# A change to a kernel

A Trainium2 kernel in raw Bass. Each change is traced through the code before it is run; then its result is given, and at the end why.

## The inputs

From the reference program:

~~~python
kernel_name = 'mk_flamingo_gated_d1_seqx_r2_5f55a1'
~~~

The reference program's inputs, by name, type and shape:

~~~text
x: float32 [8, 512, 512]
ctx_1024: float32 [8, 512, 512]
g_xattn: float32 [1]
g_ffn: float32 [1]
L0_xattn_wqg: float32 [512]
L0_xattn_bqg: float32 [512]
L0_xattn_wkg: float32 [512]
L0_xattn_bkg: float32 [512]
L0_xattn_wvg: float32 [512]
L0_xattn_bvg: float32 [512]
L0_xattn_wql: float32 [512]
L0_xattn_bql: float32 [512]
L0_xattn_wkl: float32 [512]
L0_xattn_bkl: float32 [512]
L0_xattn_wvl: float32 [512]
L0_xattn_bvl: float32 [512]
L0_xattn_wp: float32 [512]
L0_xattn_bp: float32 [512]
L0_ffn_w1: float32 [2048, 512]
L0_ffn_b1: float32 [2048]
L0_ffn_w2: float32 [512, 2048]
L0_ffn_b2: float32 [512]
~~~

## The kernel

This version passes the check below. Parts that the changes do not touch are left out, as marked.

~~~python
from contextlib import ExitStack
import concourse.bass as bass
from concourse import mybir
P = 128
F32 = mybir.dt.float32
BF16 = mybir.dt.bfloat16
F16 = mybir.dt.float16
I16 = mybir.dt.int16
ALU = mybir.AluOpType
ACT = mybir.ActivationFunctionType
AX = mybir.AxisListType
EPS = 1e-5
QP = 127.0
MIN_RANGE = 1e-6
MAGIC = 12582912.0
def gated_xattn_ffn(nc, x, ctx, ctxT, gates, cols, turned, b2, rows, blocks, w1T, w2T, out):
    B, N, D = x.shape
    HID = w1T.shape[1]
    NH = D // P
    NT = N // P
    KH = HID // P
    T = B * NT
    SCALE = float(D) ** -0.5
    PIECES = 8
    PW = NH * HID // PIECES
    SLOTS = 3
    CH = 4
    CW = KH // CH * N
    SPILLED = B - SLOTS
    MAXIMA = B * CH - 2 + 2 * KH // CH
    PAIR = 2 * P + 1
    PLAIN = 2
    HK = KH // 2
    HN = N // 2
# ... lines 35 to 40 left out
    spill = nc.dram_tensor("spilled_hidden", (SPILLED * CH, P, CW), F32, kind="Internal").ap()
    with ExitStack() as es:
        def sb(name, shape, dt):
            return es.enter_context(nc.sbuf_tensor(name, shape, dt))
        def sem(name):
            return es.enter_context(nc.semaphore(name))
        X = sb("X", [P, B, NT, D], F32)
# ... lines 48 to 54 left out
        def part(n):
            taken[0] += n
            assert taken[0] <= 528
            return small[:, taken[0] - n:taken[0]]
# ... lines 59 to 65 left out
        half, ve2, sums, nmean, ssq, mxd, rstd, recs = (part(T) for _ in range(8))
        b2t = small[:, 0:D]
# ... lines 68 to 76 left out
        def cut(n):
            place[0] += n
            assert place[0] <= 2 * CH * CW
            return flat[:, place[0] - n:place[0]]
# ... lines 81 to 83 left out
        RUNS = NT * NH // 2 - 1
# ... lines 85 to 112 left out
        B11, B12, B21, B22 = (w2v[:, HK * r:HK * r + HK, HN * c:HN * c + HN] for r in range(2) for c in range(2))
        T1, T2, T3, T4 = B12, blocks_w[:, 0], blocks_w[:, 2], blocks_w[:, 1]
        hq16 = w1q[:, :].bitcast(I16).rearrange("p (c k n) -> p c k n", c=CH, n=N)
        WQ, BQ, WV, BV = \
            [[colv[:, (4 * g + c) * NH:(4 * g + c + 1) * NH] for g in range(2)] for c in range(4)]
        WP = colv[:, 8 * NH:9 * NH]
        B1 = colv[:, 9 * NH:9 * NH + KH]
        PS = es.enter_context(nc.psum_tensor("PS", [P, 8, 512], F32))
# ... lines 121 to 127 left out
        OUT_BANK = [0, 1, 6, 7]
        def spread(bank):
            return PS[:, bank, 0:P]
        H_BANK = [0, 1, 2, 3, 6, 7]
        def hidden_bank(s, h):
            return H_BANK[(KH * s + h) % len(H_BANK)]
# ... lines 134 to 171 left out
        h_done, gelu_done, hm_done = (sem(n) for n in ("h_done", "gelu_done", "hm_done"))
# ... lines 173 to 175 left out
        b2_done, xb_done, hy_done, hq_done = (sem(n) for n in ("b2_done", "xb_done", "hy_done", "hq_done"))
        hq_used = [sem(f"hq_used{c}") for c in range(CH - 1)]
        product_done = sem("product_done")
        hq_half = sem("hq_half")
        weight_sums, t1_done, multiplied, added = (sem(n) for n in ("weight_sums", "t1_done", "multiplied", "added"))
        a11_done, a12_done, a22_done, s1_done, s2_done, s3_done, s4_done = (sem(n) for n in
            ("a11_done", "a12_done", "a22_done", "s1_done", "s2_done", "s3_done", "s4_done"))
        out_done, stored = sem("out_done"), sem("stored")
        def keys(b, i, a, h):
            return k_sb[b % 2][:, i, a, h * (P + 1):h * (P + 1) + P]
        def key_tile(b, i):
            k = k_sb[b % 2][:, i]
            return bass.AP(tensor=k.tensor, offset=k.offset, ap=[k.ap[0], [PAIR, NH // 2], [P + 1, 2], [1, P]])
        def key_loads(b):
            return 48 * (b // 2) + 48
        def loads(b):
            return 16 * (b // 2) + 16
        def wait(eng, semaphore, n):
            if n > 0:
                eng.wait_ge(semaphore, n)
        def groups(eng, body):
            for g in range(B):
                body(g, g % SLOTS, g // SLOTS, g == B - 1)
        def positions(eng, body):
            for p in range(B):
                body(p, (p + SPILLED) % B, (p + SPILLED) % SLOTS, p // SLOTS, p % 2)
        def place_of(p):
            return (p + SPILLED) % B, (p + SPILLED) % SLOTS
        def numbers(p, rows, k):
            y = ring16[:, place_of(p)[1] * CH + 2 * k:place_of(p)[1] * CH + 2 * k + 2, 0:CW]
            return y.rearrange("p c (k n) -> p c k n", n=N)[:, :, :, HN * rows:HN * rows + HN]
        def own(p, c):
            return blocks_r[:, place_of(p)[1] * CH + c, CW:2 * CW].rearrange("p (k n) -> p k n", n=HN)
        def split(operand):
            return operand.rearrange("p (c k) n -> p c k n", c=2)
        def A11(p):
            return own(p, 0)
        def S1(p):
            return own(p, 1)
        def S2(p):
            return own(p, 2)
        def A12(p):
            return own(p, 3)
        def S4(p):
            return blocks_h[:, 0]
        def S3(p):
            return blocks_h[:, 1 + 2 * (p % 2)]
        def A22(p):
            return blocks_h[:, 2]
        LAST_BANK = {0: 0, 1: 2, 2: 7}
        def bank_of(p, n):
            return LAST_BANK[n] if p == B - 1 else (3 * (p - PLAIN) + n) % 8
        def sums_of(p, n):
            if (p, n) == (B - 1, 0):
                return PS[:, 0:2, 0:HN]
            return PS[:, bank_of(p, n), :].rearrange("p (j n) -> p j n", j=2)
        def order(p):
            first = [(p, 1), (p, 5)] + ([(p - 1, 4)] if p > PLAIN else []) + [(p, 6), (p, 2)]
            return first + ([(p, 3), (p, 7)] if p < B - 1 else [(p, 7), (p, 3), (p, 4)])
        TURN = {product: n + 1 for n, product in enumerate(m for p in range(PLAIN, B) for m in order(p))}
        def count(p):
            return p - PLAIN + 1
        block = es.enter_context(nc.Block())
        @block.sync
        def _(sp):
            def load_x(b):
                sp.dma_start(X[:, b, :, :], x_v[b]).then_inc(x_in[b], 16)
            def load_k(b):
                wait(sp, ks_step, 3 * (b - 1))
                wait(sp, g_done, b - 1)
                k, c = k_flat[b % 2], ctx_v[b].rearrange("p i d -> p (i d)")
                sp.dma_start(k[:, P + 1:P + 1 + RUNS * PAIR].rearrange("p (r e) -> p r e", e=PAIR)[:, :, 0:2 * P],
                             c[:, P:P + RUNS * 2 * P].rearrange("p (r e) -> p r e", e=2 * P)).then_inc(k_in[b % 2], 16)
                sp.dma_start(keys(b, 0, 0, 0), c[:, 0:P]).then_inc(k_in[b % 2], 16)
                sp.dma_start(keys(b, NT - 1, NH // 2 - 1, 1), c[:, NT * D - P:NT * D]).then_inc(k_in[b % 2], 16)
            def load_cT(b):
                wait(sp, o_done, 4 * (b - 1))
                sp.dma_start(cT_sb[b % 2], ctxT[b]).then_inc(cT_in[b % 2], 16)
            def load_w1(k):
                sp.dma_start(w_stage.rearrange("p (k a n) -> p k a n", k=NH, n=PW)[:, k], w1_v[:, k]).then_inc(w1_in[k], 16)
            def load_w2(q):
                if q < PIECES - 1:
                    sp.wait_ge(w1q_done, q + 1)
                else:
                    sp.wait_ge(w1v_done, 1)
                sp.dma_start(w_stage[:, bass.ds(q * PW, PW)].rearrange("p (k n) -> p k n", n=D),
                             w2_v[q]).then_inc(w2_in[2 * q // PIECES], 16)
# ... lines 263 to 285 left out
            for g in range(SPILLED):
                for c in range(CH):
                    sp.wait_ge(gelu_done, KH * g + (c + 1) * KH // CH + len(H_BANK))
                    sp.dma_start(spill[g * CH + c], ring[:, (g % SLOTS) * CH + c, :]).then_inc(spilled[g % SLOTS], 16)
            for p in range(B):
                g = (p - 1 + SPILLED) % B
                if p > PLAIN:
                    sp.wait_ge(added, TURN[p - 1, 4])
                    sp.dma_start(out_v[g], X[:, g, :, :]).then_inc(stored, 16)
                if p + SLOTS < B:
                    for c in range(CH):
                        if p < PLAIN:
                            sp.wait_ge(hq_done, KH * p + (c + 1) * KH // CH)
                        elif c == 0:
                            sp.wait_ge(s2_done, count(p))
                            sp.wait_ge(s3_done, count(p))
                            sp.wait_ge(multiplied, TURN[p, 1])
                        elif c == 1:
                            sp.wait_ge(multiplied, TURN[p, 5])
                        elif c == 2:
                            sp.wait_ge(a22_done, count(p))
                            sp.wait_ge(s4_done, count(p))
                            sp.wait_ge(multiplied, TURN[p, 6])
                        else:
                            sp.wait_ge(multiplied, TURN[p, 2])
                        if p == 0 and c == 0:
                            for n in range(SLOTS):
                                sp.wait_ge(spilled[n], 16 * CH * len(range(n, SPILLED, SLOTS)) + 1)
                        sp.dma_start(ring[:, place_of(p)[1] * CH + c, :],
                                     spill[place_of(p + SLOTS)[0] * CH + c]).then_inc(back_in[place_of(p)[1]][c], 16)
                if 1 <= p <= PLAIN:
                    sp.wait_ge(out_done, NT * (p + 2))
                    sp.dma_start(out_v[g], X[:, g, :, :]).then_inc(stored, 16)
            g = place_of(B - 1)[0]
            sp.wait_ge(added, TURN[B - 1, 7])
            sp.dma_start(out_v[g, :, 2:4, HN:D], X[:, g, 2:4, HN:D]).then_inc(stored, 16)
            sp.wait_ge(added, TURN[B - 1, 3])
            sp.dma_start(out_v[g, :, 0:2, :], X[:, g, 0:2, :]).then_inc(stored, 16)
            for j in range(2):
                sp.wait_ge(added, TURN[B - 1, 4] + j)
                sp.dma_start(out_v[g, :, 2 + j, 0:HN], X[:, g, 2 + j, 0:HN]).then_inc(stored, 16)
            sp.wait_ge(stored, 16 * (B - 1 + 4))
        @block.gpsimd
        def _(pool):
            for semaphore in [xqT_done, hm_done, product_done] + spilled + hq_used + [a for c in back_in for a in c]:
                pool.sem_inc(semaphore, 1)
            nc.gpsimd.memset(ident[:, :], 0.0).then_inc(zeroed, 1)
            nc.gpsimd.memset(half[:, :], -0.5).then_inc(consts, 1)
            nc.gpsimd.memset(sel, 0.0).then_inc(zeroed, 1)
            nc.gpsimd.memset(first_row, 0.0).then_inc(zeroed, 1)
# ... lines 336 to 346 left out
            def rstd_x(b):
                pool.wait_ge(aggr_done, 4 * b + 4)
                wait(pool, q_done, 4 * b)
                nc.gpsimd.tensor_scalar(ve1[:, :], mv[:, :, 1], EPS, 1.0, ALU.add, ALU.mult).then_inc(ln_step, 1)
                nc.gpsimd.tensor_scalar(nmean1[:, :], mv[:, :, 0], -1.0, 1.0, ALU.mult, ALU.mult).then_inc(ln_step, 1)
                pool.wait_ge(ln_step, 3 * b + 2)
                nc.gpsimd.tensor_tensor(rstd1[:, :], ve1[:, :], half[:, 0:NT], ALU.pow).then_inc(ln_step, 1)
                pool.wait_ge(ln_step, 3 * b + 3)
                nc.gpsimd.tensor_tensor(nmr1[:, :], nmean1[:, :], rstd1[:, :], ALU.mult).then_inc(nmr_done, 1)
            def key_sum(b):
                pool.wait_ge(k_in[b % 2], key_loads(b))
                wait(pool, sk_done, b)
                total = ksum.rearrange("p (a h) e -> p a h e", a=2)
                nc.gpsimd.tensor_tensor(total, key_tile(b, 0), key_tile(b, 1), ALU.add).then_inc(ks_step, 1)
                for i in range(2, NT):
                    pool.wait_ge(ks_step, 3 * b + i - 1)
                    nc.gpsimd.tensor_tensor(total, total, key_tile(b, i), ALU.add).then_inc(ks_step, 1)
            def key_rows(b):
                pool.wait_ge(kc_done, b - 1)
                nc.gpsimd.tensor_tensor(Rh[0:64, :], Rh[0:64, :], rowc[0:64, :], ALU.mult).then_inc(rh_done, 1)
            def weighted(b):
                pool.wait_ge(rz_done, b + 1)
                nc.gpsimd.tensor_tensor(rw[:, :], rZ[:, :], wp2[:, :], ALU.mult).then_inc(rw_done, 1)
                pool.wait_ge(rw_done, b + 1)
                for j in range(2 * NH):
                    nc.gpsimd.tensor_scalar(E_sb[:, j, :], E_sb[:, j, :], rw[:, j:j + 1], 1.0,
                                            ALU.mult, ALU.mult).then_inc(en_done, 1)
# ... lines 374 to 384 left out
            def quantise_w1(q):
                pool.wait_ge(w1_step, 4 * NH + 4)
                w = w_stage[:, q * PW:q * PW + PW]
                nc.gpsimd.tensor_scalar(w, w, ISW1, MAGIC, ALU.mult, ALU.add).then_inc(w1y_done, 1)
                pool.wait_ge(w1y_done, q + 1)
                nc.gpsimd.tensor_scalar(w1q[:, q * PW:q * PW + PW], w, -MAGIC, 1.0, ALU.add, ALU.mult).then_inc(w1q_done, 1)
# ... lines 391 to 421 left out
            pool.wait_ge(xs_step, 4)
            nc.gpsimd.tensor_tensor(XROOT, XALL, half[:, 0:1], ALU.pow).then_inc(xs_pow, 1)
            pool.wait_ge(w2_step, 8)
            pool.wait_ge(mxd_done, B)
            for n, q in enumerate(range(CH)):
                w = w_stage[:, q * CW:(q + 1) * CW]
                nc.gpsimd.tensor_scalar(w, w, ISW2, MAGIC, ALU.mult, ALU.add).then_inc(w2y_done, 1)
                pool.wait_ge(w2y_done, n + 1)
                nc.gpsimd.tensor_scalar(w2q[:, q * CW:(q + 1) * CW], w, -MAGIC, 1.0,
                                        ALU.add, ALU.mult).then_inc(w2q_done, 1)
            pool.wait_ge(w2q_done, CH)
            pool.wait_ge(h_done, KH * (B - 2))
            nc.gpsimd.tensor_tensor(T3, B22, B12, ALU.subtract).then_inc(weight_sums, 1)
            pool.wait_ge(weight_sums, 1)
            pool.wait_ge(h_done, KH * (B - 1))
            nc.gpsimd.tensor_tensor(T2, T3, B11, ALU.add).then_inc(weight_sums, 1)
            pool.wait_ge(weight_sums, 2)
            pool.wait_ge(h_done, KH * B)
            nc.gpsimd.tensor_tensor(T4, B21, T2, ALU.subtract).then_inc(weight_sums, 1)
            def add_bias(p):
                for n in range(2):
                    xg = X[:, place_of(p)[0], 2 * n:2 * n + 2, :]
                    nc.gpsimd.tensor_tensor(xg, xg, b2t.rearrange("p (i d) -> p i d", i=1).to_broadcast([P, 2, D]),
                                            ALU.add).then_inc(xb_done, 1)
            def plain_a12(p):
                pool.wait_ge(hy_done, KH * p + KH)
                nc.gpsimd.tensor_copy(split(A12(p)), numbers(p, 0, 1)).then_inc(a12_done, 1)
            def plain_a22(p):
                if p == PLAIN:
                    pool.wait_ge(hq_used[2], PLAIN + 1)
                else:
                    pool.wait_ge(multiplied, TURN[p - 1, 4])
                nc.gpsimd.tensor_copy(split(A22(p)), numbers(p, 1, 1)).then_inc(a22_done, 1)
            pool.wait_ge(b2_done, 1)
            for p in range(PLAIN):
                add_bias(p)
            add_bias(PLAIN)
            for p in range(PLAIN, B):
                plain_a12(p)
                if p + 1 < B:
                    add_bias(p + 1)
                plain_a22(p)
        @block.scalar
        def _(act):
            act.dma_start(row_vectors, rows).then_inc(rows_in, 16)
            act.dma_start(colv[:, :], cols).then_inc(cols_in, 16)
            act.dma_start(tg[:, :], gates.to_broadcast([P, 2])).then_inc(gates_in, 16)
            act.dma_start(acol[:, :], turned).then_inc(blocks_in, 16)
            act.dma_start(rowc[0:64, :], blocks).then_inc(blocks_in, 16)
# ... lines 471 to 489 left out
            def weights_out(b):
                act.wait_ge(t_done, b + 1)
                wait(act, c_done, b)
                for g in range(2):
                    nc.scalar.activation(Tn_sb[:, NH * g:NH * g + NH, :], psT[:, NH * g:NH * g + NH, :],
                                         ACT.Copy).then_inc(tn_done, 1)
            def key_copy(b):
                act.wait_ge(sk_done, b + 1)
                act.wait_ge(r_done, b)
                nc.scalar.activation(Rh[0:64, :], psK, ACT.Identity, scale=1.0, bias=acol[0:64, 64:65]).then_inc(kc_done, 1)
            def left_rows(b):
                act.wait_ge(aT_done, b + 1)
                wait(act, r_done, b)
                nc.scalar.activation(L_sb[0:64, :], psA, ACT.Copy).then_inc(L_done, 1)
            def local_out(b):
                wait(act, o_done, 4 * (b - 1))
                for h in range(NH):
                    nc.scalar.activation(M_sb[b % 2][:, h, :], psT[:, NH + h, :], ACT.Copy,
                                         scale=WV[1][:, h:h + 1]).then_inc(tl_done, 1)
            def normalise(b):
                act.wait_ge(nmr_done, b + 1)
                wait(act, g_done, b - 1)
                for i in range(NT if b > 1 else 2):
                    nc.scalar.activation(q_sb[b % 2][:, i].rearrange("p h d -> p (h d)"), X[:, b, i, :], ACT.Identity,
                                         scale=rstd1[:, i:i + 1], bias=nmr1[:, i:i + 1]).then_inc(q_done, 1)
            def exponentials(b):
                wait(act, t_done, b)
                wait(act, rz_done, b)
                for j in range(2 * NH):
                    act.wait_ge(s_done, 8 * b + j + 1)
                    nc.scalar.activation(E_sb[:, j, :], S_sb[:, j, :], ACT.Exp, scale=-1.0, bias=nb[:, j:j + 1],
                                         accum_out=Z[:, j:j + 1]).then_inc(exp_done, 1)
            def quantise_last_w1():
                act.wait_ge(w1_step, 4 * NH + 4)
                w = w_stage[:, (PIECES - 1) * PW:PIECES * PW]
                nc.scalar.activation(w, w, ACT.Copy, scale=ISW1, bias=MAGIC).then_inc(w1a_step, 1)
                act.wait_ge(w1a_step, 1)
                nc.scalar.activation(w1q[:, (PIECES - 1) * PW:PIECES * PW], w, ACT.Copy, scale=1.0,
                                     bias=-MAGIC).then_inc(w1v_done, 1)
# ... lines 529 to 569 left out
            act.wait_ge(scales, 1)
            def group(g, s, turn, last):
                act.wait_ge(spilled[s], 16 * CH * turn + 1)
                for h in range(KH):
                    c = h // (KH // CH)
                    if h == 0:
                        act.wait_ge(hm_done, turn * (CH * SLOTS) + 1)
                    if g == 1 and h == KH // 2:
                        act.wait_ge(xT_done, 3)
                    if g == 2 and h % (KH // CH) == 0:
                        act.wait_ge(w2q_done, c + 1)
                    act.wait_ge(h_done, KH * g + h + 1)
                    nc.scalar.activation(ring[:, s * CH + c, (h % CH) * N:(h % CH + 1) * N], PS[:, hidden_bank(s, h), :], ACT.Gelu,
                                         scale=SC1, bias=bias1[:, h:h + 1]).then_inc(gelu_done, 1)
            groups(act, group)
            act.wait_ge(h_done, KH * B)
            act.dma_start(b2t, b2.to_broadcast([P, D])).then_inc(b2_in, 16)
            act.wait_ge(hscale, 1)
            for k in range(2 * KH // CH):
                c, n = k // (KH // CH), k % (KH // CH)
                a = N // 2 if k == 0 else 0
                nc.scalar.activation(hq16[:, c, n, a:N], ring[:, (SPILLED % SLOTS) * CH + c, n * N + a:(n + 1) * N],
                                     ACT.Copy, scale=ISH).then_inc(hy_done, 1)
            def chunk(s, turn, c):
                act.wait_ge(back_in[s][c], 16 * turn + 1)
                nc.scalar.activation(ring16[:, s * CH + c, 0:CW], ring[:, s * CH + c, :], ACT.Copy,
                                     scale=ISH).then_inc(hy_done, KH // CH)
            def position(p, g, s, turn, par):
                for c in range(2 if p == 0 else 1, CH):
                    chunk(s, turn, c)
                if p < B - 1:
                    n = (s + 1) % SLOTS
                    chunk(n, turn + (1 if n == SPILLED % SLOTS else 0), 0)
            positions(act, position)
        @block.vector
        def _(dve):
            V = nc.vector
            dve.sem_inc(out_done, 2 * NT)
            def normalise(b):
                dve.wait_ge(nmr_done, b + 1)
                for i in (2, 3):
                    V.tensor_scalar(q_sb[b % 2][:, i].rearrange("p h d -> p (h d)"), X[:, b, i, :], rstd1[:, i:i + 1],
                                    nmr1[:, i:i + 1], ALU.mult, ALU.add).then_inc(q_done, 1)
            def tile_statistics(b, tiles):
                for i in tiles:
                    if i == 0:
                        dve.wait_ge(first_in if b == 0 else x_in[b], 16)
                        wait(dve, aggr_done, 4 * b)
                    if b == 0 and i == 2:
                        dve.wait_ge(x_in[0], 16)
                    V.bn_stats(st[:, i, :], X[:, b, i, :]).then_inc(bn_done, 1)
            def joined_statistics(b):
                wait(dve, nmr_done, b)
                for i in range(NT):
                    dve.wait_ge(bn_done, 4 * b + i + 1)
                    V.bn_aggr(mv[:, i, :], st[:, i, :]).then_inc(aggr_done, 1)
            def statistics(b):
                tile_statistics(b, range(NT))
                joined_statistics(b)
            def columns(b):
                dve.wait_ge(g_done, b + 1)
                wait(dve, aT_done, b)
                sums_q = psS.rearrange("p (g a) h -> p g a h", g=1).to_broadcast([P, 2, 2, 2])
                wq = colv[:, 0:8 * NH].rearrange("p (g c a h) -> p g c a h", g=2, c=4, a=2)[:, :, 0]
                V.tensor_tensor(acol[:, 0:64].rearrange("p (g r a h) -> p g r a h", g=2, a=2, h=2)[:, :, 0],
                                sums_q, wq, ALU.mult).then_inc(a_done, 1)
# ... lines 636 to 644 left out
            def key_rows(b):
                dve.wait_ge(sk_done, b + 1)
                wait(dve, r_done, b)
                V.scalar_tensor_tensor(Rh[0:64, :], psK, acol[0:64, 64:65], rowc[0:64, :], ALU.add,
                                       ALU.mult).then_inc(rh_done, 1)
            def scores(b):
                dve.wait_ge(r_done, b + 1)
                dve.wait_ge(gw_done, 2 * b + 2)
                for j in range(2 * NH):
                    V.tensor_tensor_reduce(S_sb[:, j, :], S_sb[:, j, :], psR[:, j, :], -SCALE, 3.0e38, ALU.add, ALU.min,
                                           nb[:, j:j + 1]).then_inc(s_done, 1)
            def largest_square(b):
                dve.wait_ge(sq_done, 4 * b + 4)
                V.tensor_reduce(mxd[:, 4 * b:4 * b + 4], sq_sb, AX.X, ALU.max).then_inc(mxd_done, 1)
            def largest_of_tiles(b, tiles):
                out = q_sb[0].rearrange("p i h d -> p i (h d)") if b == B - 1 else sq_sb
                for i in tiles:
                    dve.wait_ge(sq_done, 4 * b + i + 1)
                    mm = V.tensor_reduce(mxd[:, 4 * b + i:4 * b + i + 1], out[:, i], AX.X, ALU.max)
                if NT - 1 in tiles:
                    mm.then_inc(mxd_done, 1)
            def w1_max(pieces):
                for n in pieces:
                    dve.wait_ge(w1_in[n // 4], 16)
                    V.tensor_reduce(w1max[:, n:n + 1], w_stage[:, n * HID // 4:(n + 1) * HID // 4], AX.X, ALU.max,
                                    apply_absolute_value=True).then_inc(w1_step, 1)
            def w1_scale():
                dve.wait_ge(w1_all, 1)
                V.tensor_reduce(W1ALL, spread(6), AX.X, ALU.max).then_inc(w1_step, 1)
                dve.wait_ge(w1_step, 4 * NH + 2)
                V.tensor_scalar(SW1, W1ALL, MIN_RANGE, 1.0 / QP, ALU.max, ALU.mult).then_inc(w1_step, 1)
                dve.wait_ge(w1_step, 4 * NH + 3)
                V.reciprocal(ISW1, SW1).then_inc(w1_step, 1)
            def w2_max(k):
                dve.wait_ge(w2_in[k // 2], 16 * PIECES // 2)
                V.tensor_reduce(w2max4[:, k:k + 1], w_stage[:, k * CW:(k + 1) * CW], AX.X, ALU.max,
                                apply_absolute_value=True).then_inc(w2_step, 1)
            def reciprocals(b):
                dve.wait_ge(exp_done, 8 * b + 8)
                wait(dve, rw_done, b)
                V.reciprocal(rZ[:, :], Z[:, :]).then_inc(rz_done, 1)
            def weighted(b):
                dve.wait_ge(rz_done, b + 1)
                V.tensor_tensor(rw[:, :], rZ[:, :], wp2[:, :], ALU.mult).then_inc(rw_done, 1)
                dve.wait_ge(rw_done, b + 1)
                for j in range(2 * NH):
                    V.tensor_scalar(E_sb[:, j, :], E_sb[:, j, :], rw[:, j:j + 1], None, ALU.mult).then_inc(en_done, 1)
# ... lines 692 to 700 left out
            def constant_row(b):
                dve.wait_ge(scaled, 2 * NH + 3)
                dve.wait_ge(c_done, b + 1)
                wait(dve, o_done, 4 * b)
                V.tensor_tensor(c_sb, psC, bpt, ALU.add).then_inc(row_done, 1)
            def value_weights(b):
                dve.wait_ge(tn_done, 2 * b + 1)
                for h in range(NH):
                    dve.wait_ge(tl_done, NH * b + h + 1)
                    V.scalar_tensor_tensor(M_sb[b % 2][:, h, :], psT[:, h, :], WV[0][:, h:h + 1], M_sb[b % 2][:, h, :],
                                           ALU.mult, ALU.add).then_inc(m_done, 1)
            def add_product(b, tiles):
                for i in tiles:
                    dve.wait_ge(o_done, 4 * b + i + 1)
                    V.scalar_tensor_tensor(X[:, b, i, :], PS[:, OUT_BANK[i], :], 1.0, X[:, b, i, :], ALU.mult, ALU.add,
                                           accum_out=sums[:, 4 * b + i:4 * b + i + 1]).then_inc(x2_done, 1)
# ... lines 717 to 804 left out
            def x_scale():
                V.reciprocal(SX, ISX).then_inc(xs_step, 1)
                dve.wait_ge(xs_step, 6)
                V.tensor_tensor(SC1, SX, SW1, ALU.mult).then_inc(xs_step, 1)
                dve.wait_ge(xs_step, 7)
                V.tensor_scalar(bias1[:, :], B1, SC1, None, ALU.mult).then_inc(scales, 1)
            def quantise_first():
                yt = ring16[:, 3, 0:NH * N].rearrange("p (k n) -> p k n", k=NH)
                def shifted(k):
                    V.tensor_scalar(yt[:, k], PS[:, 2 + k, :], ISX, None, ALU.mult).then_inc(y_done, 2)
                def integers(k):
                    if k % 2 == 0:
                        dve.wait_ge(y_done, k + 2)
                    else:
                        dve.wait_ge(ya_done, (k + 1) // 2)
                    V.tensor_copy(xqT[:, 0, k], yt[:, k]).then_inc(x0_done, 1)
# ... lines 821 to 845 left out
            def evacuate(g, s):
                dve.wait_ge(xT_done, g + 1)
                for n in range(2):
                    V.tensor_copy(xqT[:, s, 2 * n:2 * n + 2], psX[:, 2 * n:2 * n + 2]).then_inc(xqT_done, 1)
# ... lines 850 to 898 left out
            def finish(p, g, par):
                dve.wait_ge(xb_done, 2 * p + 2)
                for i in range(NT):
                    dve.wait_ge(product_done, NT * p + i + 2)
                    xi = X[:, g, i, :]
                    V.scalar_tensor_tensor(xi, PS[:, par * NT + i, :], SC2, xi, ALU.mult, ALU.add).then_inc(out_done, 1)
            def chunk(p, s, c):
                dve.wait_ge(hy_done, KH * p + (c + 1) * KH // CH)
                if c < CH - 1:
                    dve.wait_ge(hq_used[c], p + 1)
                else:
                    dve.wait_ge(product_done, NT * p + 1)
                V.tensor_copy(hq[:, c].rearrange("p k n -> p (k n)"), ring16[:, s * CH + c, 0:CW]).then_inc(hq_done, KH // CH)
# ... lines 912 to 915 left out
            V.tensor_copy(hq[:, 0, 0, 0:N // 2], hq16[:, 0, 0, 0:N // 2]).then_inc(hq_half, 1)
            V.scalar_tensor_tensor(SC2, SH, SW2, tg[:, 1:2], ALU.mult, ALU.mult).then_inc(hs_step, 1)
            for k in range(2 * KH // CH):
                c, n = k // (KH // CH), k % (KH // CH)
                a = N // 2 if k == 0 else 0
                dve.wait_ge(hy_done, k + 1)
                V.tensor_copy(hq[:, c, n, a:N], hq16[:, c, n, a:N]).then_inc(hq_done, 1)
            for c in range(2, CH - 1):
                chunk(0, SPILLED % SLOTS, c)
            dve.wait_ge(hs_step, 4)
            dve.wait_ge(b2_in, 16)
            V.tensor_scalar(b2t, b2t, SC2, None, ALU.mult).then_inc(b2_done, 1)
            def plain_a11(p):
                dve.wait_ge(hy_done, KH * p + KH // 2)
                V.tensor_copy(split(A11(p)), numbers(p, 0, 0)).then_inc(a11_done, 1)
            def first_sum(p):
                dve.wait_ge(hy_done, KH * p + KH)
                V.tensor_tensor(split(S1(p)), numbers(p, 1, 0), numbers(p, 1, 1), ALU.add).then_inc(s1_done, 1)
            def second_sum(p):
                dve.wait_ge(s1_done, count(p))
                V.tensor_tensor(split(S2(p)), split(S1(p)), numbers(p, 0, 0), ALU.subtract).then_inc(s2_done, 1)
            def third_sum(p):
                if p == PLAIN:
                    dve.wait_ge(hq_used[1], PLAIN + 1)
                elif p == PLAIN + 1:
                    dve.wait_ge(product_done, NT * PLAIN + 1)
                else:
                    dve.wait_ge(multiplied, TURN[p - 2, 7])
                V.tensor_tensor(split(S3(p)), numbers(p, 0, 0), numbers(p, 1, 0), ALU.subtract).then_inc(s3_done, 1)
            def fourth_sum(p):
                dve.wait_ge(s2_done, count(p))
                if p == PLAIN:
                    dve.wait_ge(hq_used[0], PLAIN + 1)
                else:
                    dve.wait_ge(multiplied, TURN[p - 1, 3])
                V.tensor_tensor(split(S4(p)), numbers(p, 0, 1), split(S2(p)), ALU.subtract).then_inc(s4_done, 1)
            def quarter(p, product, bank, rows, cols):
                g = place_of(p)[0]
                if product == 1:
                    dve.wait_ge(xb_done, 2 * p + 2)
                if product in (2, 3, 7):
                    dve.wait_ge(added, TURN[p, {2: 1, 3: 6, 7: 5}[product]])
                dve.wait_ge(multiplied, TURN[p, product])
                x = X[:, g, 2 * rows:2 * rows + 2, HN * cols:HN * cols + HN]
                V.scalar_tensor_tensor(x, sums_of(p, bank), SC2, x, ALU.mult, ALU.add).then_inc(added, 1)
            def position(p, g, s, turn, par):
                n = p + 1
                if p < PLAIN:
                    chunk(p, s, CH - 1)
                    if n < PLAIN:
                        for c in range(CH - 1):
                            chunk(n, (s + 1) % SLOTS, c)
                    else:
                        plain_a11(n)
                        dve.wait_ge(weight_sums, 2)
                        dve.wait_ge(hq_used[1], PLAIN + 1)
                        V.tensor_tensor(T1, B12, B11, ALU.subtract).then_inc(t1_done, 1)
                        first_sum(n)
                        second_sum(n)
                    finish(p, g, par)
                    return
                quarter(p, 1, 0, 0, 0)
                fourth_sum(p)
                quarter(p, 5, 2, 1, 1)
                third_sum(p)
                if p > PLAIN:
                    quarter(p - 1, 4, 0, 1, 0)
                quarter(p, 6, 0, 0, 1)
                if n < B:
                    plain_a11(n)
                    quarter(p, 2, 1, 0, 0)
                    first_sum(n)
                    quarter(p, 3, 2, 0, 1)
                    second_sum(n)
                    quarter(p, 7, 0, 1, 1)
                else:
                    quarter(p, 2, 1, 0, 0)
                    quarter(p, 7, 0, 1, 1)
                    quarter(p, 3, 2, 0, 1)
                    for j in range(2):
                        dve.wait_ge(multiplied, TURN[p, 4] + j)
                        x = X[:, g, 2 + j, 0:HN]
                        V.scalar_tensor_tensor(x, sums_of(p, 0)[:, j], SC2, x,
                                               ALU.mult, ALU.add).then_inc(added, 1)
            positions(dve, position)
        @block.tensor
        def _(pe):
            def keep_warm(n, bank=2):
                for _ in range(n):
                    nc.tensor.matmul(PS[:, bank, 0:P], ident[:, :], ident[:, :], start=True, stop=True)
            def across(bank, column):
                return nc.tensor.transpose(spread(bank), column.to_broadcast([P, P]), ident[:, :])
            def gram(b):
# ... lines 1009 to 1019 left out
            def key_sums(b):
                wait(pe, s_done, 8 * b)
                pe.wait_ge(ks_step, 3 * b + 3)
                nc.tensor.matmul(psK, sel, ksum.rearrange("p h e -> p (h e)"), start=True, stop=True).then_inc(sk_done, 1)
            def turn_columns(b):
                pe.wait_ge(a_done, b + 1)
                nc.tensor.transpose(psA, acol[:, 0:64], ident[:, :]).then_inc(aT_done, 1)
            def rank_terms(b):
                pe.wait_ge(L_done, b + 1)
                pe.wait_ge(rh_done, b + 1)
                for g in range(2):
                    mm = nc.tensor.matmul(PS[:, 4 + g, :], L_sb[32 * g:32 * g + 32, :], Rh[32 * g:32 * g + 32, :],
                                          start=True, stop=True)
                mm.then_inc(r_done, 1)
# ... lines 1034 to 1168 left out
            keep_warm(3, 4)
            def plain(p, par):
                pe.wait_ge(out_done, NT * (p + 1))
                for c in range(CH):
                    pairs = [(k, i) for k in range(KH // CH) for i in range(NT)]
                    if c == CH - 1:
                        pairs = [(k, i) for i in range(NT) for k in range(KH // CH)]
                    for k, i in pairs:
                        kk = c * (KH // CH) + k
                        if p == 0 and kk == 0 and i == 0:
                            pe.wait_ge(hq_half, 2)
                        elif p == 0 and kk == 0 and i == NT // 2:
                            pe.wait_ge(hq_done, 1)
                        elif i == 0:
                            pe.wait_ge(hq_done, KH * p + kk + 1)
                        mm = nc.tensor.matmul(PS[:, par * NT + i, :], hq[:, c, k, i * P:(i + 1) * P], w2v[:, kk, :],
                                              start=(kk == 0), stop=(kk == KH - 1))
                        if kk == KH - 1:
                            mm.then_inc(product_done, 1)
                    if c < CH - 1:
                        mm.then_inc(hq_used[c], 1)
            def product(p, bank, left, right, start):
                for j in range(2):
                    for k in range(HK):
                        mm = nc.tensor.matmul(sums_of(p, bank)[:, j], left[:, k, j * P:(j + 1) * P], right[:, k, :],
                                              start=(start and k == 0 and (j == 0 or (p, bank) == (B - 1, 0))),
                                              stop=(k == HK - 1), skip_group_check=True)
                    if (p, j) == (B - 1, 0) and right is T4:
                        mm.then_inc(multiplied, 1)
                mm.then_inc(multiplied, 1)
            def product_4(p):
                pe.wait_ge(weight_sums, 3)
                pe.wait_ge(a22_done, count(p))
                pe.wait_ge(added, TURN[p, 7])
                product(p, 0, A22(p), T4, False)
            def product_3(p):
                pe.wait_ge(s4_done, count(p))
                pe.wait_ge(added, TURN[p, 5])
                product(p, 2, S4(p), B22, False)
            def product_7(p):
                pe.wait_ge(s3_done, count(p))
                pe.wait_ge(added, TURN[p, 6])
                product(p, 0, S3(p), T3, False)
            def position(p, g, s, turn, par):
                if p < PLAIN:
                    plain(p, par)
                    return
                if p < PLAIN + 2:
                    pe.wait_ge(out_done, NT * (p + 1))
                else:
                    pe.wait_ge(added, TURN[p - 2, 4])
                pe.wait_ge(a11_done, count(p))
                product(p, 0, A11(p), B11, True)
                pe.wait_ge(t1_done, 1)
                pe.wait_ge(s1_done, count(p))
                product(p, 2, S1(p), T1, True)
                if p > PLAIN:
                    product_4(p - 1)
                pe.wait_ge(s2_done, count(p))
                pe.wait_ge(added, TURN[p, 1])
                product(p, 0, S2(p), T2, False)
                pe.wait_ge(a12_done, count(p))
                product(p, 1, A12(p), B21, True)
                if p < B - 1:
                    product_3(p)
                    product_7(p)
                else:
                    product_7(p)
                    product_3(p)
                    product_4(p)
            positions(pe, position)
_OUT = ((8, 512, 512), "float32")
def kernel(**inputs):
# ... lines 1242 to 1246 left out
    B, N, D = v["x"].shape
    NH = D // P
    def vec(n):
        return v["L0_xattn_" + n]
    def col(a):
        return a.reshape(-1, P).T
    def blocks():
        m = np.zeros((2, 32, D), np.float32)
        for g, c in enumerate("gl"):
            for r, n in enumerate(("bk", "wk", "bk")):
                for h in range(NH):
                    m[g, NH * r + h, h * P:(h + 1) * P] = vec(n + c)[h * P:(h + 1) * P]
        return m.reshape(64, D)
    def turned():
        m = np.zeros((P, 65), np.float32)
        for g, c in enumerate("gl"):
            for r in (1, 2):
                m[:, 32 * g + NH * r:32 * g + NH * r + NH] = col(vec("bq" + c))
            m[32 * g:32 * g + NH, 64] = 1.0
            m[32 * g + 2 * NH:32 * g + 3 * NH, 64] = N
        return m
# ... lines 1268 to 1283 left out
    args = [nc.dram_tensor(n, a.shape, mb.dt.from_np(a.dtype), kind="ExternalInput").ap() for n, a in arrays.items()]
    args.append(nc.dram_tensor("out_0", _OUT[0], mb.dt.from_np(np.dtype(_OUT[1])), kind="ExternalOutput").ap())
# ... lines 1286 to 1289 left out
~~~

## The check

Each version is built for the chip and then run in the instruction-level simulator with its race detector on. The run must end, and the outputs must be finite and agree with the reference within bounds. A version can fail by a data race, a semaphore race, a deadlock, NaN or inf, wrong values, a read of memory that it has not written, or a refusal by the build. The simulator fills memory that was never written with NaN and refuses most reads of bytes that still belong to an earlier tile. The race detector takes semaphore waits and drains, with what follows from them, as order. Queue order serves between TensorE's matmuls and transposes, except in the row-tile case below; on another engine it does not order a compute instruction's write after an earlier compute instruction's read, whatever the distance. It also counts as data races, when nothing orders them, two engines on one PSUM bank and 32-partition quadrant, reads included; two matmuls from different row tiles of one tiling mode into one bank and quadrant; and two Pool instructions in which different Q7 cores both read or both write the same 16 partitions, the cores being counted from each operand's start partition. A wait on an engine's compute instruction covers its earlier compute instructions. Most reads of SBUF or PSUM bytes last written under another tensor's name are refused, padding included.

## Change 1, to the kernel above

~~~diff
--- before.py
+++ after.py
@@ -222,17 +222,33 @@
             return blocks_h[:, 1 + 2 * (p % 2)]
         def A22(p):
             return blocks_h[:, 2]
-        LAST_BANK = {0: 0, 1: 2, 2: 7}
+        LAST_BANK = (3, 4, 6)
         def bank_of(p, n):
-            return LAST_BANK[n] if p == B - 1 else (3 * (p - PLAIN) + n) % 8
+            return LAST_BANK[n] if p == B - 1 else 3 * (p % 2) + n
         def sums_of(p, n):
-            if (p, n) == (B - 1, 0):
-                return PS[:, 0:2, 0:HN]
+            if (p, n) == (B - 1, 1):
+                return PS[:, 4:6, 0:HN]
             return PS[:, bank_of(p, n), :].rearrange("p (j n) -> p j n", j=2)
+        def pair_of(p, first, second):
+            ps = PS[:, bank_of(p, first), :]
+            return bass.AP(tensor=ps.tensor, offset=ps.offset,
+                           ap=[ps.ap[0], [(bank_of(p, second) - bank_of(p, first)) * D, 2], [HN, 2], [1, HN]])
+        def quarter_of(p, rows, cols):
+            return X[:, place_of(p)[0], 2 * rows:2 * rows + 2, HN * cols:HN * cols + HN]
+        def quarters_of(p, first, second):
+            a, b = quarter_of(p, *first), quarter_of(p, *second)
+            return bass.AP(tensor=a.tensor, offset=a.offset, ap=[a.ap[0], [b.offset - a.offset, 2], [D, 2], [1, HN]])
         def order(p):
             first = [(p, 1), (p, 5)] + ([(p - 1, 4)] if p > PLAIN else []) + [(p, 6), (p, 2)]
             return first + ([(p, 3), (p, 7)] if p < B - 1 else [(p, 7), (p, 3), (p, 4)])
         TURN = {product: n + 1 for n, product in enumerate(m for p in range(PLAIN, B) for m in order(p))}
+        def additions(p):
+            if p == B - 1:
+                return [(p, 1), (p, 5), (p - 1, 4), (p, 6), (p, 2), (p, 7), (p, 3), (p, 4)]
+            return [(p, 5)] + ([(p - 1, 4)] if p > PLAIN else []) + [(p, 2), (p, 7)]
+        ADDED = {product: n + 1 for n, product in enumerate(m for p in range(PLAIN, B) for m in additions(p))}
+        def added_to(p, product):
+            return ADDED[p, product if p == B - 1 else {1: 5, 6: 2, 3: 7}.get(product, product)]
         def count(p):
             return p - PLAIN + 1
         block = es.enter_context(nc.Block())
@@ -290,7 +306,7 @@
             for p in range(B):
                 g = (p - 1 + SPILLED) % B
                 if p > PLAIN:
-                    sp.wait_ge(added, TURN[p - 1, 4])
+                    sp.wait_ge(added, ADDED[p - 1, 4])
                     sp.dma_start(out_v[g], X[:, g, :, :]).then_inc(stored, 16)
                 if p + SLOTS < B:
                     for c in range(CH):
@@ -317,12 +333,12 @@
                     sp.wait_ge(out_done, NT * (p + 2))
                     sp.dma_start(out_v[g], X[:, g, :, :]).then_inc(stored, 16)
             g = place_of(B - 1)[0]
-            sp.wait_ge(added, TURN[B - 1, 7])
+            sp.wait_ge(added, ADDED[B - 1, 7])
             sp.dma_start(out_v[g, :, 2:4, HN:D], X[:, g, 2:4, HN:D]).then_inc(stored, 16)
-            sp.wait_ge(added, TURN[B - 1, 3])
+            sp.wait_ge(added, ADDED[B - 1, 3])
             sp.dma_start(out_v[g, :, 0:2, :], X[:, g, 0:2, :]).then_inc(stored, 16)
             for j in range(2):
-                sp.wait_ge(added, TURN[B - 1, 4] + j)
+                sp.wait_ge(added, ADDED[B - 1, 4] + j)
                 sp.dma_start(out_v[g, :, 2 + j, 0:HN], X[:, g, 2 + j, 0:HN]).then_inc(stored, 16)
             sp.wait_ge(stored, 16 * (B - 1 + 4))
         @block.gpsimd
@@ -435,32 +451,6 @@
             pool.wait_ge(weight_sums, 1)
             pool.wait_ge(h_done, KH * (B - 1))
             nc.gpsimd.tensor_tensor(T2, T3, B11, ALU.add).then_inc(weight_sums, 1)
-            pool.wait_ge(weight_sums, 2)
-            pool.wait_ge(h_done, KH * B)
-            nc.gpsimd.tensor_tensor(T4, B21, T2, ALU.subtract).then_inc(weight_sums, 1)
-            def add_bias(p):
-                for n in range(2):
-                    xg = X[:, place_of(p)[0], 2 * n:2 * n + 2, :]
-                    nc.gpsimd.tensor_tensor(xg, xg, b2t.rearrange("p (i d) -> p i d", i=1).to_broadcast([P, 2, D]),
-                                            ALU.add).then_inc(xb_done, 1)
-            def plain_a12(p):
-                pool.wait_ge(hy_done, KH * p + KH)
-                nc.gpsimd.tensor_copy(split(A12(p)), numbers(p, 0, 1)).then_inc(a12_done, 1)
-            def plain_a22(p):
-                if p == PLAIN:
-                    pool.wait_ge(hq_used[2], PLAIN + 1)
-                else:
-                    pool.wait_ge(multiplied, TURN[p - 1, 4])
-                nc.gpsimd.tensor_copy(split(A22(p)), numbers(p, 1, 1)).then_inc(a22_done, 1)
-            pool.wait_ge(b2_done, 1)
-            for p in range(PLAIN):
-                add_bias(p)
-            add_bias(PLAIN)
-            for p in range(PLAIN, B):
-                plain_a12(p)
-                if p + 1 < B:
-                    add_bias(p + 1)
-                plain_a22(p)
         @block.scalar
         def _(act):
             act.dma_start(row_vectors, rows).then_inc(rows_in, 16)
@@ -594,13 +584,26 @@
                 act.wait_ge(back_in[s][c], 16 * turn + 1)
                 nc.scalar.activation(ring16[:, s * CH + c, 0:CW], ring[:, s * CH + c, :], ACT.Copy,
                                      scale=ISH).then_inc(hy_done, KH // CH)
-            def position(p, g, s, turn, par):
-                for c in range(2 if p == 0 else 1, CH):
-                    chunk(s, turn, c)
-                if p < B - 1:
-                    n = (s + 1) % SLOTS
-                    chunk(n, turn + (1 if n == SPILLED % SLOTS else 0), 0)
-            positions(act, position)
+            def rows_of(p):
+                for c in range(2 if p == 0 else 0, CH):
+                    chunk(place_of(p)[1], p // SLOTS, c)
+            def plain_a12(p):
+                act.wait_ge(hy_done, KH * p + KH)
+                nc.scalar.activation(split(A12(p)), numbers(p, 0, 1), ACT.Copy).then_inc(a12_done, 1)
+            def plain_a22(p):
+                if p == PLAIN:
+                    act.wait_ge(hq_used[2], PLAIN + 1)
+                else:
+                    act.wait_ge(multiplied, TURN[p - 1, 4])
+                nc.scalar.activation(split(A22(p)), numbers(p, 1, 1), ACT.Copy).then_inc(a22_done, 1)
+            for p in range(PLAIN + 1):
+                rows_of(p)
+            plain_a12(PLAIN)
+            for p in range(PLAIN + 1, B):
+                rows_of(p)
+                plain_a22(p - 1)
+                plain_a12(p)
+            plain_a22(B - 1)
         @block.vector
         def _(dve):
             V = nc.vector
@@ -949,54 +952,73 @@
                 else:
                     dve.wait_ge(multiplied, TURN[p - 1, 3])
                 V.tensor_tensor(split(S4(p)), numbers(p, 0, 1), split(S2(p)), ALU.subtract).then_inc(s4_done, 1)
-            def quarter(p, product, bank, rows, cols):
-                g = place_of(p)[0]
-                if product == 1:
-                    dve.wait_ge(xb_done, 2 * p + 2)
-                if product in (2, 3, 7):
-                    dve.wait_ge(added, TURN[p, {2: 1, 3: 6, 7: 5}[product]])
+            def add_bias(p, half):
+                xg = X[:, place_of(p)[0], 2 * half:2 * half + 2, :]
+                V.tensor_tensor(xg, xg, b2t.rearrange("p (i d) -> p i d", i=1).to_broadcast([P, 2, D]),
+                                ALU.add).then_inc(xb_done, 1)
+            def add_quarter(p, product, bank, rows, cols):
                 dve.wait_ge(multiplied, TURN[p, product])
-                x = X[:, g, 2 * rows:2 * rows + 2, HN * cols:HN * cols + HN]
+                x = quarter_of(p, rows, cols)
                 V.scalar_tensor_tensor(x, sums_of(p, bank), SC2, x, ALU.mult, ALU.add).then_inc(added, 1)
+            def add_pair(p, product, banks, first, second):
+                dve.wait_ge(multiplied, TURN[p, product])
+                x = quarters_of(p, first, second)
+                V.scalar_tensor_tensor(x, pair_of(p, *banks), SC2, x, ALU.mult, ALU.add).then_inc(added, 1)
+            def plain(p, g, s, par):
+                n = p + 1
+                chunk(p, s, CH - 1)
+                add_bias(p, 0)
+                add_bias(p, 1)
+                if n < PLAIN:
+                    for c in range(CH - 1):
+                        chunk(n, (s + 1) % SLOTS, c)
+                else:
+                    plain_a11(n)
+                    dve.wait_ge(weight_sums, 2)
+                    V.tensor_tensor(T4, B21, T2, ALU.subtract).then_inc(weight_sums, 1)
+                    dve.wait_ge(hq_used[1], PLAIN + 1)
+                    V.tensor_tensor(T1, B12, B11, ALU.subtract).then_inc(t1_done, 1)
+                    first_sum(n)
+                    second_sum(n)
+                    add_bias(n, 0)
+                    add_bias(n, 1)
+                finish(p, g, par)
             def position(p, g, s, turn, par):
                 n = p + 1
                 if p < PLAIN:
-                    chunk(p, s, CH - 1)
-                    if n < PLAIN:
-                        for c in range(CH - 1):
-                            chunk(n, (s + 1) % SLOTS, c)
-                    else:
-                        plain_a11(n)
-                        dve.wait_ge(weight_sums, 2)
-                        dve.wait_ge(hq_used[1], PLAIN + 1)
-                        V.tensor_tensor(T1, B12, B11, ALU.subtract).then_inc(t1_done, 1)
-                        first_sum(n)
-                        second_sum(n)
-                    finish(p, g, par)
+                    plain(p, g, s, par)
                     return
-                quarter(p, 1, 0, 0, 0)
                 fourth_sum(p)
-                quarter(p, 5, 2, 1, 1)
                 third_sum(p)
-                if p > PLAIN:
-                    quarter(p - 1, 4, 0, 1, 0)
-                quarter(p, 6, 0, 0, 1)
-                if n < B:
-                    plain_a11(n)
-                    quarter(p, 2, 1, 0, 0)
-                    first_sum(n)
-                    quarter(p, 3, 2, 0, 1)
-                    second_sum(n)
-                    quarter(p, 7, 0, 1, 1)
-                else:
-                    quarter(p, 2, 1, 0, 0)
-                    quarter(p, 7, 0, 1, 1)
-                    quarter(p, 3, 2, 0, 1)
+                dve.wait_ge(xb_done, 2 * p + 2)
+                if n == B:
+                    add_quarter(p, 1, 1, 0, 0)
+                    add_quarter(p, 5, 2, 1, 1)
+                    add_quarter(p - 1, 4, 1, 1, 0)
+                    add_quarter(p, 6, 1, 0, 1)
+                    dve.wait_ge(added, ADDED[p, 1])
+                    add_quarter(p, 2, 0, 0, 0)
+                    dve.wait_ge(added, ADDED[p, 5])
+                    add_quarter(p, 7, 1, 1, 1)
+                    dve.wait_ge(added, ADDED[p, 6])
+                    add_quarter(p, 3, 2, 0, 1)
                     for j in range(2):
                         dve.wait_ge(multiplied, TURN[p, 4] + j)
                         x = X[:, g, 2 + j, 0:HN]
-                        V.scalar_tensor_tensor(x, sums_of(p, 0)[:, j], SC2, x,
-                                               ALU.mult, ALU.add).then_inc(added, 1)
+                        V.scalar_tensor_tensor(x, sums_of(p, 1)[:, j], SC2, x, ALU.mult, ALU.add).then_inc(added, 1)
+                    return
+                add_pair(p, 5, (1, 2), (0, 0), (1, 1))
+                if p > PLAIN:
+                    add_quarter(p - 1, 4, 1, 1, 0)
+                plain_a11(n)
+                add_bias(n, 0)
+                dve.wait_ge(added, ADDED[p, 5])
+                add_pair(p, 2, (0, 1), (0, 0), (0, 1))
+                first_sum(n)
+                second_sum(n)
+                dve.wait_ge(added, ADDED[p, 2])
+                add_pair(p, 7, (2, 1), (0, 1), (1, 1))
+                add_bias(n, 1)
             positions(dve, position)
         @block.tensor
         def _(pe):
@@ -1191,7 +1213,7 @@
                 for j in range(2):
                     for k in range(HK):
                         mm = nc.tensor.matmul(sums_of(p, bank)[:, j], left[:, k, j * P:(j + 1) * P], right[:, k, :],
-                                              start=(start and k == 0 and (j == 0 or (p, bank) == (B - 1, 0))),
+                                              start=(start and k == 0 and (j == 0 or (p, bank) == (B - 1, 1))),
                                               stop=(k == HK - 1), skip_group_check=True)
                     if (p, j) == (B - 1, 0) and right is T4:
                         mm.then_inc(multiplied, 1)
@@ -1199,16 +1221,16 @@
             def product_4(p):
                 pe.wait_ge(weight_sums, 3)
                 pe.wait_ge(a22_done, count(p))
-                pe.wait_ge(added, TURN[p, 7])
-                product(p, 0, A22(p), T4, False)
+                pe.wait_ge(added, added_to(p, 7))
+                product(p, 1, A22(p), T4, False)
             def product_3(p):
                 pe.wait_ge(s4_done, count(p))
-                pe.wait_ge(added, TURN[p, 5])
+                pe.wait_ge(added, added_to(p, 5))
                 product(p, 2, S4(p), B22, False)
             def product_7(p):
                 pe.wait_ge(s3_done, count(p))
-                pe.wait_ge(added, TURN[p, 6])
-                product(p, 0, S3(p), T3, False)
+                pe.wait_ge(added, added_to(p, 6))
+                product(p, 1, S3(p), T3, False)
             def position(p, g, s, turn, par):
                 if p < PLAIN:
                     plain(p, par)
@@ -1216,19 +1238,19 @@
                 if p < PLAIN + 2:
                     pe.wait_ge(out_done, NT * (p + 1))
                 else:
-                    pe.wait_ge(added, TURN[p - 2, 4])
+                    pe.wait_ge(added, ADDED[p - 2, 4])
                 pe.wait_ge(a11_done, count(p))
-                product(p, 0, A11(p), B11, True)
+                product(p, 1, A11(p), B11, True)
                 pe.wait_ge(t1_done, 1)
                 pe.wait_ge(s1_done, count(p))
                 product(p, 2, S1(p), T1, True)
                 if p > PLAIN:
                     product_4(p - 1)
                 pe.wait_ge(s2_done, count(p))
-                pe.wait_ge(added, TURN[p, 1])
-                product(p, 0, S2(p), T2, False)
+                pe.wait_ge(added, added_to(p, 1))
+                product(p, 1, S2(p), T2, False)
                 pe.wait_ge(a12_done, count(p))
-                product(p, 1, A12(p), B21, True)
+                product(p, 0, A12(p), B21, True)
                 if p < B - 1:
                     product_3(p)
                     product_7(p)
~~~

### Trace

1. Diff, in order.
 - Banks: `LAST_BANK` becomes (3, 4, 6), `bank_of` becomes `3 * (p % 2) + n`, and the last two-bank sum moves to banks 4 and 5. New access patterns: `pair_of`, `quarters_of`. New counts: `additions`, `ADDED`, `added_to`.
 - Sync: the `added` waits use `ADDED`.
 - Pool: T4, `add_bias`, `plain_a12`, `plain_a22` and `pool.wait_ge(b2_done, 1)` are removed.
 - Scalar: `rows_of`, and A12 and A22 as ACT copies.
 - Vector: T4, `add_bias`, `add_pair`, `add_quarter`, new order. Touches `xb_done`, `weight_sums`, `added`, `b2t`, X.
 - Tensor: products 1, 6, 7, 4 use n=1, product 2 uses n=0, and the waits follow.

2. Banks. B=8, PLAIN=2. Even p takes 0..2, odd p takes 3..5. For p=2, `out_done` 12 is the initial 8 plus the 4 of finish(0), which freed banks 0..3. For p=3, `out_done` 16 covers banks 3, 4, 5. For p=4, `ADDED[2, 4]` follows every read of p=2. For p=7, banks 3, 4, 5 were last used at p=5, and `ADDED[5, 4]` covers them; bank 6 was last read by finish(1). p=6 stays in 0..2. No overlap.

3. Do PE and DVE meet in a bank within p=4? `add_pair(p, 5, (1, 2), ...)` reads banks 1 and 2. Product 6 rewrites bank 1 after `added_to(p, 1)`, which maps to 5. `add_pair(p, 2, (0, 1), ...)` reads 0 and 1, while product 3 writes bank 2 after the addition of 5. Product 7 enters bank 1 after `added_to(p, 6)`, which maps to 2. Product 4 waits for the addition of 7. Each is closed by its wait.

4. Arithmetic: (0,0) receives M1 and then bank 0 (M2). (0,1) receives bank 1 (M1+M6) and then bank 2 (M5+M3). (1,1) receives M5 and then bank 1 with M7. (1,0) receives bank 1 after product 4. The same sums as before. Start flags: j=0, k=0 clears the 2 KiB bank, and j=1 then finds clear bits. For (7,1), j=1 lies in bank 5 and the changed condition gives it its own start. The Trainium skill's PSUM page states this bank-wide clearing.

5. Access patterns: `pair_of` is [bank step, 2], [256, 2], [1, 256]: three free dimensions, one PSUM input and one SBUF input. For (2, 1) the bank step is -512 from bank 2, ending within bank 1. `quarters_of` steps 2*512+256 for (0,0) to (1,1), 256 for (0,0) to (0,1), and 1024 for (0,1) to (1,1), all inside X[g]. No printed rule refuses them.

6. `ADDED`: p=2 gives 5→1, 2→2, 7→3. p=3 gives 5→4, (2,4)→5, 2→6, 7→7. The vector code issues exactly this order. In the last position the order is 1, 5, (6,4), 6, 2, 7, 3, 4 with one more increment for j=1, matching Sync's `+ j`.

7. T4: it loses `h_done, KH * B`. Is its target still read by the PE? `plain_a11(2)` waits `hy_done` 40 (KH=16 assumed), whose increments follow `act.wait_ge(h_done, KH * B)`. Closed by that wait. T2 is covered by `weight_sums` 2, and the third increment is ordered after it.

8. Scalar order, deadlock? rows_of(5) needs Sync's loads at p=2: s2, s3, s4, `a22_done` 1, products 1, 5, 6, 2. a22(2) is issued in ACT's iteration 3, before rows_of(5). a22(3) waits product (2,4), issued by PE in position 3 after a22(2). DVE in position p needs rows_of(p+1), whose loads depend on position p-2. In the last trips, rows_of(7) takes loads made after position 4, and a22(7) waits product (6,4), which PE issues before product 6 of p=7. No cycle. a12(p) precedes a22(p) on ACT, so Sync's `a22_done` wait covers both reads before chunk 2 is overwritten.

9. `xb_done`: plain(0) makes 2, plain(1) makes 4 and then 6; finish(0) waits 2, finish(1) waits 4, position 2 waits 6, position 3 waits 8, and position 7 waits 16. So X after the bias is ordered before the additions.

10. Who orders `b2t` before its new reader? The writer is `V.tensor_scalar(b2t, b2t, SC2, None, ALU.mult).then_inc(b2_done, 1)`. The only printed waiter, `pool.wait_ge(b2_done, 1)`, went away with the Pool block. The new reader is `add_bias(0, 0)` on Vector, in plain(0) after `chunk(p, s, CH - 1)`. The full path between them is `hy_done` 16, `product_done` 1, one `tensor_copy`, then the add.

11. Could one of those two waits carry the order? `product_done` starts at 1 by Pool's `sem_inc`, so 1 is met without PE. `hy_done` 16 comes from ACT, which waits `back_in[2][c]` at 1, also Pool's initial increment, plus `hscale`, whose increment precedes the write. Nothing on ACT waits for `b2_done`. Left-out lines 912 to 915 and 850 to 898 precede the write, so they cannot order it. No edge reaches the write.

12. Does Vector's queue order serve instead? The Trainium skill's VectorE page warns that the drain between Vector operations does not make a same-engine read after write safe, and that a semaphore, or in its measurement one intervening operation, removes the staleness. Here one copy intervenes, so the silicon values would probably be right. The check, however, takes waits and drains as order and, among compute instructions, grants queue order only to TensorE's matmuls and transposes, except in the row-tile case. The kernel also waits at greater distances, as with `dve.wait_ge(hs_step, 4)` before SC2 is used and `dve.wait_ge(added, ADDED[p, 5])` after several operations. The suspicion stays open as a fault.

13. Remaining places. S3's target waits product 7 of p-2, and S4's waits product 3 of p-1. T1 overwrites B12 after `hq_used[1]` 3 and `weight_sums` 2. All closed.

14. Weighing: banks, counts, sums and progress hold. One hazard remains, independent of the schedule: the scaled `b2t` is written and then read on Vector with no wait on `b2_done` or on anything after it. The forecast is a data race on `b2t` at the first `add_bias`. The doubt is whether the detector accepts the intervening copy.

Verdict before the run: it fails with a data race (chance of passing: 24 in 100).

### Result

The version was refused by the build.

~~~text
AssertionError: scalar_tensor_tensor: in1 lowers to [[16384, 128], [1280, 2], [512, 2], [1, 256]], which has 3 free dimensions of more than one element; the compiler back end takes at most two besides the partition dimension (contiguous dimensions merge: slice or rearrange the operand so that they do, or issue one scalar_tensor_tensor per outer index) (the compiler back end: "ScalarTensorTensor instruction requires 2D or 3D inputs")
  line 1022, in _: positions(dve, position)
  line 201, in positions: body(p, (p + SPILLED) % B, (p + SPILLED) % SLOTS, p // SLOTS, p % 2)
  line 1010, in position: add_pair(p, 5, (1, 2), (0, 0), (1, 1))
  line 966, in add_pair: V.scalar_tensor_tensor(x, pair_of(p, *banks), SC2, x, ALU.mult, ALU.add).then_inc(added, 1)
~~~

## Trying a fix

The build refuses `in1` of the `scalar_tensor_tensor` in `add_pair`, the X operand from `quarters_of`. For (0,0) and (1,1) its outer step is 2*512+256 = 1280, followed by [512, 2] and [1, 256]. None of these merge, so three free dimensions remain and two are allowed. The change's `add_pair(p, 5, ...)` set it off. Product 2's X pattern, with outer step 256, has the same slip; putting rows outermost would merge X but split the PSUM operand. Only product 7's pair folds. A repair must issue one instruction per quarter while `ADDED` still counts a pair once, so only the second increments `added`. Steps 10 to 12 also name a fault that the refusal would hide: `add_bias` reads the scaled `b2t` with no wait on `b2_done`. That wait is supplied in `plain`.

~~~diff
--- before.py
+++ after.py
@@ -230,13 +230,6 @@
                 return PS[:, 4:6, 0:HN]
             return PS[:, bank_of(p, n), :].rearrange("p (j n) -> p j n", j=2)
-        def pair_of(p, first, second):
-            ps = PS[:, bank_of(p, first), :]
-            return bass.AP(tensor=ps.tensor, offset=ps.offset,
-                           ap=[ps.ap[0], [(bank_of(p, second) - bank_of(p, first)) * D, 2], [HN, 2], [1, HN]])
         def quarter_of(p, rows, cols):
             return X[:, place_of(p)[0], 2 * rows:2 * rows + 2, HN * cols:HN * cols + HN]
-        def quarters_of(p, first, second):
-            a, b = quarter_of(p, *first), quarter_of(p, *second)
-            return bass.AP(tensor=a.tensor, offset=a.offset, ap=[a.ap[0], [b.offset - a.offset, 2], [D, 2], [1, HN]])
         def order(p):
             first = [(p, 1), (p, 5)] + ([(p - 1, 4)] if p > PLAIN else []) + [(p, 6), (p, 2)]
@@ -963,9 +956,12 @@
             def add_pair(p, product, banks, first, second):
                 dve.wait_ge(multiplied, TURN[p, product])
-                x = quarters_of(p, first, second)
-                V.scalar_tensor_tensor(x, pair_of(p, *banks), SC2, x, ALU.mult, ALU.add).then_inc(added, 1)
+                for bank, place in zip(banks, (first, second)):
+                    x = quarter_of(p, *place)
+                    mm = V.scalar_tensor_tensor(x, sums_of(p, bank), SC2, x, ALU.mult, ALU.add)
+                mm.then_inc(added, 1)
             def plain(p, g, s, par):
                 n = p + 1
                 chunk(p, s, CH - 1)
+                dve.wait_ge(b2_done, 1)
                 add_bias(p, 0)
                 add_bias(p, 1)
~~~

Each addition now takes one bank and one X quarter, the operand shapes the kernel used before. The two quarters of a pair are disjoint, and a wait on the second covers the first, so `ADDED` and the PE's bank waits keep their meaning. The `b2_done` wait follows its increment in the Vector queue and cannot deadlock. The remaining risk is a race between the moved bias, T4 or ACT copies and left-out accesses, or a further refused operand. Chance of passing: 76 in 100.

The patched version passed the check.

The run confirms that one quarter per instruction builds and that the patched program passes; it was not run on a chip. The patch cures the refusal for the check and gives up the fused pairs. The "must" in the plan was too strong: by the message's count, product 7's pair folds to two free dimensions in both operands and could have stayed one instruction. "One bank" holds for the additions in `add_pair`; in the last position `sums_of(p, 1)` still spans banks 4 and 5. The wait on `b2_done` was not tested alone, so the race is not proven. `ADDED` still counts by pair, so product 6 waits for quarter (1,1) too, more order than bank 1 needs; separate counts would mend that.

## Why change 1 failed

The rule comes from the message: `scalar_tensor_tensor` takes at most two free dimensions of more than one element, counted for an operand after contiguous dimensions merge.

Two neighbouring free dimensions of these operands merge when the outer step equals the inner step times the inner count. A half-width quarter of X has rows D = 512 apart and runs of HN = 256, so it already holds two free dimensions that cannot merge. A third, placed outermost as here, survives unless its step is 2*512 = 1024, the distance from the upper rows to the lower ones in the same columns.

The PSUM side is different. The two halves of a sum lie side by side in a bank, so they fold into one run of 512 elements, which leaves room for a step between banks.

Before the change, `quarter` took one sum and one quarter of X per instruction, so no operand had a third dimension.

On a chip. The build refuses this version, so no program exists and nothing reaches a chip.

The trace in hindsight. Step 5 went wrong. It computed the decisive numbers, "2*512+256 for (0,0) to (1,1)", counted three free dimensions only for `pair_of`, and closed with "No printed rule refuses them". That closes on the absence of a rule, and staying inside X[g] says nothing about the instruction's rank. It also did not merge dimensions, which would have separated the PSUM pattern from the X pattern. Step 14 carried the slip on when it named `b2t` as the one hazard that remains.

The printed code gave a warning. The old `quarter` and the last position's adds keep X to two free dimensions or a single run, and the pair form was new. The Trainium skill's page on DVE scalar operands calls `s3s3d3_tt` "three 3-D patterns", a hint that operand rank depends on the instruction layout, though it gives no limit for this one.

Steps 10 to 12 forecast a race on `b2t`. The build stopped before any simulation, so no run tested that forecast. In the printed failing code, neither wait between the write and the first `add_bias`, on `hy_done` and on `product_done`, depends on the write. The patched version adds `dve.wait_ge(b2_done, 1)` in `plain`; its pass shows that the wait is harmless, not that it was needed.

To carry over. When a change gives `scalar_tensor_tensor` a new operand pattern, hand-built or sliced, write out the [step, count] list of every operand, merge what is contiguous, and count the free dimensions left: more than two are refused.
